# A change to a kernel

A Trainium2 kernel in raw Bass. Each change is traced through the code before it is run; then its result is given, and at the end why.

## The inputs

From the reference program:

~~~python
kernel_name = 'mk_gnn_resnorm_d1_gnn_r8_5acdc9'
~~~

The reference program's inputs, by name, type and shape:

~~~text
x: float32 [12500, 256]
src: int32 [200000]
dst: int32 [200000]
L0_gnn_Wk: float32 [256, 256]
L0_gnn_bk: float32 [256]
L0_gnn_Wq: float32 [256, 256]
L0_gnn_bq: float32 [256]
L0_gnn_Wv: float32 [256, 256]
L0_gnn_bv: float32 [256]
L0_gnn_Wa: float32 [256, 256]
L0_gnn_ba: float32 [256]
L0_gnn_rel_att: float32 [8, 32, 32]
L0_gnn_rel_msg: float32 [8, 32, 32]
L0_gnn_rel_pri: float32 [8]
L0_gnn_skip: float32 []
~~~

## The kernel

This version passes the check below. Parts that the changes do not touch are left out, as marked.

~~~python
from contextlib import ExitStack
import math
import concourse.bass as bass
from concourse import mybir
ALU = mybir.AluOpType
ACT = mybir.ActivationFunctionType
AX = mybir.AxisListType
F32 = mybir.dt.float32
I32 = mybir.dt.int32
P = 128
G = 17
C = P * G
BIG = 1e30
FAR = float(1 << 22)
EPS = 1e-5
PAIRS = [(g, min(2, G - g)) for g in range(0, G, 2)]
NQ = len(PAIRS)
TGROUPS = [(g, min(4, G - g)) for g in range(0, G, 4)]
NT = len(TGROUPS)
class Chunk:
    def __init__(self, turn, off):
        self.turn, self.off, self.par = turn, off, off % 2
    def done(self, per=1, credit=0, back=0):
        return self.turn * (2 * per) + ((self.off + 1) * per + credit - back)
    def landed(self, per=16):
        return self.turn * per + (self.off // 2 + 1) * per
    def number(self):
        return self.turn * 2 + self.off
    def next(self):
        return Chunk(self.turn, self.off + 1)
    def prev(self):
        return Chunk(self.turn, self.off - 1)
def gnn_program(nc, x, src, dst, Wk, bk, Wq, bq, Wv, bv, Wa, ba, rel_att, rel_msg, rel_pri, skip, out):
    N, D = x.shape
    E = src.shape[0]
    H, DK, _ = rel_att.shape
    HPB = P // DK
    assert D == 2 * P and H * DK == D and H == 8
    W = -(-N // P)
    ROWS = 125
    RC = E // ROWS
    assert ROWS * RC == E and W + 1 <= P
    J = E // C + 1
    SM = 2 * ((W + J + 6) // 2)
    WC = H * (DK + 1)
    WX = WC + H + 1
    assert SM <= 512
    TAIL = 16 * (-(-(4 * C + 16) // 16))
    EP = 1 + E + TAIL
    NPAIR = -(-N // (2 * P))
    PL = NPAIR // 2
    assert NPAIR == 2 * PL + 1
    with ExitStack() as ctx:
        def sb(name, shape, dt=F32):
            return ctx.enter_context(nc.sbuf_tensor(name, shape, dt))
        def sem(name):
            return ctx.enter_context(nc.semaphore(name))
        kv_dram = nc.dram_tensor("kv_rows", (N, 2 * D), F32, kind="Internal").ap()
        src_pad = nc.dram_tensor("src_pad", (EP,), I32, kind="Internal").ap()
        dst_pad = nc.dram_tensor("dst_pad", (EP,), I32, kind="Internal").ap()
        bank = [ctx.enter_context(nc.psum_tensor(f"bank{i}", [P, 512], F32)) for i in range(8)]
# ... lines 62 to 67 left out
        TAILT = ps_small[0:H, 0:P]
        HEADT = ps_small[0:H, P:2 * P]
        CARRYT = [ps_small[:, (k + 2) * P:(k + 3) * P] for k in range(2)]
        NMAX = ps_agg[:, WC:WX]
# ... lines 72 to 83 left out
        bab = sb("bab", [P, D])
        skc = sb("skc", [P, 5])
# ... lines 86 to 132 left out
        xw = sb("xw", [P, 2, D])
        xwT = sb("xwT", [P, D])
        qf = sb("qf", [P, 2, D])
        res = sb("res", [P, 2, D])
# ... lines 137 to 149 left out
        state = sb("state", [P, H, DK + 1])
        part = sb("part", [P, H, DK + 1])
        cell = sb("cell", [P, 16])
        zz = sb("zz", [P, 2, H])
        tn = sb("tn", [P, D])
        tT = sb("tT", [P, D])
        yy = sb("yy", [P, D])
        scratch = sb("scratch", [P, D])
        eps_c = sb("eps_c", [P, 1])
        ln = sb("ln", [P, 9])
        outb = sb("outb", [P, 2, D])
        wts_in = sem("wts_in")
        row_in = sem("row_in")
        drow_in = sem("drow_in")
        pads_in = sem("pads_in")
        consts = sem("consts")
        idm = sem("idm")
        rz = sem("rz")
        pool_step = sem("pool_step")
# ... lines 169 to 185 left out
        idx_in = sem("idx_in")
        xw_in = [sem("xw_in0"), sem("xw_in1")]
        e1_done = sem("e1_done")
        gat = [[sem(f"gat{b}_{q}") for q in range(NQ)] for b in range(2)]
        q_edge = sem("q_edge")
        q_used = sem("q_used")
        oh_dist = sem("oh_dist")
        oh_ready = sem("oh_ready")
        oh_T = sem("oh_T")
        oh_Tc = sem("oh_Tc")
        mask_T = sem("mask_T")
        win_T = sem("win_T")
        win_Tc = sem("win_Tc")
        win_q = sem("win_q")
        q_done = sem("q_done")
        res_done = sem("res_done")
        masks_ready = sem("masks_ready")
        tail_ready = sem("tail_ready")
        tail_T = sem("tail_T")
        across_ready = sem("across_ready")
        carry_T = sem("carry_T")
        d_ready = sem("d_ready")
        ex_ready = sem("ex_ready")
        dab_ready = sem("dab_ready")
        ab_ready = sem("ab_ready")
        w_ready = sem("w_ready")
        agg_done = sem("agg_done")
        agg_read = sem("agg_read")
        tn_ready = sem("tn_ready")
        tn_T = sem("tn_T")
        tn_Tc = sem("tn_Tc")
        y_mm = sem("y_mm")
        yy_ready = sem("yy_ready")
        ln_step = sem("ln_step")
        rs_ready = sem("rs_ready")
        fin_done = sem("fin_done")
        out_done = sem("out_done")
        dstep = sem("dstep")
        def bc(ap, axis, n):
            shape = list(ap.shape)
            return ap.unsqueeze(axis).to_broadcast(shape[:axis] + [n] + shape[axis:])
        def heads(ap):
            dims = " ".join("abc"[:len(ap.shape) - 1])
            return ap.rearrange(f"{dims} (h d) -> {dims} h d", h=H)
        def turns(eng):
            eng.wait_ge(tables, 1)
            return eng.value_load(cnt_i[0:1, 0:1], min_val=1, max_val=SM // 2 - 1)
        N_WTS = 16 * (4 + 4 + HPB + 1 + 2 * HPB)
        N_CONST = 12
        def rows2(t, base):
            d = t.shape[1]
            return bass.AP(t.tensor, base, [[2 * d, P], [d, 2], [1, d]])
        def rows1(t, base):
            return bass.AP(t.tensor, base, [[t.shape[1], P], [1, t.shape[1]]])
        block = ctx.enter_context(nc.Block())
        @block.sync
        def _(sp):
            sp.dma_start(row1[0:1, 0:ROWS], bass.AP(dst.tensor, 0, [[RC, 1], [RC, ROWS]]),
                         allow_slow_non_contiguous=True).then_inc(row_in, 16)
            for k, wm in enumerate((Wk, Wv, Wq, Wa)):
                sp.dma_start(wl[:, k], wm.rearrange("(a p) i -> p a i", p=P)).then_inc(wts_in, 16)
            for k, bm in enumerate((bk, bv, bq, ba)):
                sp.dma_start(bcol[:, k], bm.rearrange("(a p) -> p a", p=P),
                             allow_slow_non_contiguous=True).then_inc(wts_in, 16)
            for q in range(HPB):
                sp.dma_start(pcol[DK * q:DK * q + DK, :],
                             bass.AP(rel_pri.tensor, q, [[0, DK], [HPB, 2]]),
                             allow_slow_non_contiguous=True).then_inc(wts_in, 16)
            sp.dma_start(skc[:, 0:1], bass.AP(skip.tensor, 0, [[0, P], [1, 1]])).then_inc(wts_in, 16)
            sp.wait_ge(rz, 1)
            for k, rm in enumerate((rel_att, rel_msg)):
# ... lines 257 to 267 left out
            def load_tile(t, base):
                sp.wait_ge(x_T, t.done())
                sp.dma_start(xt[:, t.par], rows2(x, base)).then_inc(x_in[t.par], 16)
            def store_tile(t, base):
                sp.wait_ge(kv_add, t.done(credit=2))
                sp.dma_start(rows2(kv_dram, base), kvs[:, t.par]).then_inc(kv_out[t.par], 16)
            STEP = 2 * P * D
# ... lines 275 to 289 left out
            def load_chunk(c, s):
# ... lines 291 to 293 left out
                sp.wait_ge(e1_done, c.done())
                sp.nop(nofuse=True)
                sp.dma_start(dst_l[:, c.par], bass.AP(dst_pad.tensor, first, [[G, P], [1, G + 2]]))\
                    .then_inc(idx_in, 16)
                sp.dma_start(src_l[:, c.par], bass.AP(src_pad.tensor, second, [[G, P], [1, G]]))\
                    .then_inc(idx_in, 16)
                sp.wait_ge(res_done, c.done())
                sp.nop(nofuse=True)
                sp.dma_start(xw[:, c.par], rows1(x, node)).then_inc(xw_in[c.par], 16)
            def store_window(c, s):
                node = sp.value_load(nb_i[0:1, bass.ds(s, 1)], min_val=0, max_val=(N - P) * D)
                sp.wait_ge(fin_done, c.done(credit=1))
                sp.nop(nofuse=True)
                sp.wait_ge(out_done, c.done(per=16, credit=32))
                sp.nop(nofuse=True)
                sp.dma_start(rows1(out, node), outb[:, c.par]).then_inc(out_done, 16)
            load_chunk(Chunk(0, 0), 0)
            load_chunk(Chunk(0, 1), 1)
            with sp.Fori(0, n) as i:
                for b in range(2):
                    c = Chunk(i, b)
                    load_chunk(c.next().next(), 2 * i + b + 2)
                    store_window(c.prev(), 2 * i + b)
            store_window(Chunk(n, -1), 2 * n)
            sp.wait_ge(out_done, n * 32 + 48)
            sp.nop(nofuse=True)
        @block.gpsimd
        def _(pool):
            step = [0]
            def after(ins):
                step[0] += 1
                ins.then_inc(pool_step, 1)
                pool.wait_ge(pool_step, step[0])
# ... lines 327 to 333 left out
            pool.iota(thr[:, 0:1], pattern=[[0, 1]], base=0, channel_multiplier=P,
                      allow_small_or_imprecise_dtypes=True).then_inc(consts, 1)
            pool.iota(thr[:, 1:2], pattern=[[0, 1]], base=0, channel_multiplier=1,
                      allow_small_or_imprecise_dtypes=True).then_inc(consts, 1)
            pool.iota(iota_s[:, :], pattern=[[1, SM]], base=0, channel_multiplier=0,
                      allow_small_or_imprecise_dtypes=True).then_inc(consts, 1)
            pool.iota(iota_c[:, :], pattern=[[C, J]], base=C, channel_multiplier=0,
                      allow_small_or_imprecise_dtypes=True).then_inc(consts, 1)
            pool.iota(iota_n[:, :], pattern=[[1, P]], base=0, channel_multiplier=0,
                      allow_small_or_imprecise_dtypes=True).then_inc(consts, 1)
            after(pool.memset(lower[:, :], 1.0))
            pool.affine_select(out=lower[:, :], in_=lower[:, :], compare_op=ALU.is_gt, fill=0.0,
# ... lines 346 to 371 left out
            def gather(c):
                pool.wait_ge(e1_done, c.done(credit=1))
                pool.nop(nofuse=True)
                for q, (g0, gn) in enumerate(PAIRS):
                    pool.wait_ge(w_ready, c.done(per=NQ, credit=q + 1, back=NQ))
                    pool.nop(nofuse=True)
                    for g in range(g0, g0 + gn):
                        pool.indirect_dma_start(
                            out=kv[:, c.par, g, :], out_offset=None, in_=kv_dram,
                            in_offset=bass.IndirectOffsetOnAxis(ap=gidx[:, c.par, g:g + 1], axis=0),
                            bounds_check=last_row, oob_is_err=False).then_inc(gat[c.par][q], 16)
            gather(Chunk(0, 0))
            with pool.Fori(0, n) as i:
                for b in range(2):
                    gather(Chunk(i, b).next())
        @block.tensor
        def _(pe):
            pe.wait_ge(wts_in, N_WTS)
            pe.wait_ge(consts, N_CONST)
            pe.wait_ge(fold_in, 1)
            for k in range(4):
                for a in range(2):
                    r = rfold[:, k, a] if k < 3 else ident[:, :]
                    for kh in range(2):
                        nc.tensor.matmul(bank[2 * k][:, kh * D + a * P:kh * D + (a + 1) * P],
                                         wl[:, k, a, kh * P:(kh + 1) * P], r, start=True, stop=True)
                    last = nc.tensor.matmul(bank[2 * k + 1][:, a * P:(a + 1) * P], bwide[:, k, a], r,
                                            start=True, stop=True)
                last.then_inc(fold_mm, 1)
            pe.wait_ge(fold_cp, 4)
            pe.wait_ge(tab_in, 1)
            nc.tensor.matmul(bank[0][:, 0:ROWS], ones[0:1, :], rowf[0:1, 0:ROWS], start=True, stop=True)\
                .then_inc(tab_mm, 1)
            pe.wait_ge(tab_in, 2)
            nc.tensor.matmul(bank[1][:, 0:1], diff[:, :], tcol[:, 2:3], start=True, stop=True).then_inc(tab_mm, 1)
            pe.wait_ge(tab_in, 3)
            nc.tensor.matmul(bank[2][:, 0:1], lower[0:W, :], tcol[0:W, 4:5], start=True, stop=True)
# ... lines 409 to 414 left out
            def project(t):
                pe.wait_ge(x_in[t.par], t.landed())
                pe.wait_ge(x_Tc, t.done())
                for j in range(2):
# ... lines 419 to 436 left out
            def window_q_T(c):
                pe.wait_ge(xw_in[c.par], c.landed())
                pe.wait_ge(q_done, c.done(credit=1))
                for kh in range(2):
                    last = nc.tensor.transpose(ps_win[:, kh * P:(kh + 1) * P], xw[:, c.par, kh * P:(kh + 1) * P],
                                               ident[:, :])
                last.then_inc(win_T, 1)
            def window_q_mm(c):
                pe.wait_ge(win_Tc, c.done())
                for kh in range(2):
                    last = nc.tensor.matmul(ps_win[:, D:2 * D], xwT[:, kh * P:(kh + 1) * P], wq[:, kh],
                                            start=(kh == 0), stop=(kh == 1))
                last.then_inc(win_q, 1)
            def spread_q(c, q):
                if q == 0:
                    pe.wait_ge(q_done, c.done(credit=2))
                pe.wait_ge(q_used, c.done(per=NQ, credit=q + 1, back=NQ))
                g0, gn = PAIRS[q]
                if g0 % 4 == 0:
                    pe.wait_ge(oh_Tc, c.done(per=NT, credit=2 + g0 // 4 + 1, back=NT))
                for g in range(g0, g0 + gn):
                    last = nc.tensor.matmul(ps_q[(c.par + q) % 2][:, (g - g0) * D:(g - g0 + 1) * D],
                                            onehotT[:, c.par, g], qf[:, c.par], start=True, stop=True)
                last.then_inc(q_edge, 1)
            def transpose_onehots(c, t):
                g0, gn = TGROUPS[t]
                pe.wait_ge(oh_ready, c.done(per=NT, credit=t + 1, back=NT))
                if t == NT - 1:
                    pe.wait_ge(masks_ready, c.done())
                pe.wait_ge(oh_Tc, c.done(per=NT, credit=t + 1, back=NT))
                for g in range(g0, g0 + gn):
                    last = nc.tensor.transpose(ps_t[(c.par + t) % 2][:, (g - g0) * P:(g - g0 + 1) * P],
                                               onehot[:, c.par, g], ident[:, :])
                if t == NT - 1:
                    for m in range(2):
                        last = nc.tensor.transpose(ps_t[(c.par + t) % 2][0:H, (m + 2) * P:(m + 3) * P],
                                                   mlc[:, m], ident[:, :])
                last.then_inc(oh_T, 1)
            def finish_T(c):
                pe.wait_ge(tn_ready, c.done(credit=1))
                for kh in range(2):
                    last = nc.tensor.transpose(ps_fin[:, kh * P:(kh + 1) * P], tn[:, kh * P:(kh + 1) * P],
                                               ident[:, :])
                last.then_inc(tn_T, 1)
            def finish_mm(c):
                pe.wait_ge(tn_Tc, c.done(credit=1))
                for kh in range(2):
                    last = nc.tensor.matmul(ps_fin[:, D:2 * D], tT[:, kh * P:(kh + 1) * P], wa[:, kh],
                                            start=(kh == 0), stop=(kh == 1))
                last.then_inc(y_mm, 1)
            def aggregate(c, q):
                pe.wait_ge(w_ready, c.done(per=NQ, credit=NQ + q + 1))
                g0, gn = PAIRS[q]
                for g in range(g0, g0 + gn):
                    last = nc.tensor.matmul(ps_agg[:, 0:WX], onehot[:, c.par, g], wv[:, g],
                                            start=(g == 0), stop=(g == G - 1))
                last.then_inc(agg_done, 1)
            c0 = Chunk(0, 0)
            window_q_T(c0)
            window_q_mm(c0)
            window_q_T(c0.next())
            window_q_mm(c0.next())
            for t in range(NT):
                transpose_onehots(c0, t)
            for t in range(3):
                transpose_onehots(c0.next(), t)
            for q in range(NQ):
                spread_q(c0, q)
            n = turns(pe)
            with pe.Fori(0, n) as i:
                for b in range(2):
                    c = Chunk(i, b)
                    prev, next1, next2 = c.prev(), c.next(), c.next().next()
                    spread_q(next1, 0)
                    spread_q(next1, 1)
                    pe.wait_ge(tail_ready, c.done())
                    nc.tensor.transpose(TAILT, bmax[:, :, G - 1], ident[:, :])
                    nc.tensor.transpose(HEADT, bmax[:, :, 0], ident[:, :]).then_inc(tail_T, 1)
                    transpose_onehots(next1, 3)
                    pe.wait_ge(across_ready, c.done())
                    nc.tensor.transpose(CARRYT[0], xs[:, 0:P], ident[:, :])
                    nc.tensor.transpose(CARRYT[1], ys[:, 1:P + 1], ident[:, :]).then_inc(carry_T, 1)
                    transpose_onehots(next1, 4)
                    finish_T(prev)
                    pe.wait_ge(agg_read, c.done())
                    for q in range(NQ):
                        aggregate(c, q)
                        if q == 0:
                            finish_mm(prev)
                        if q + 2 < NQ:
                            spread_q(next1, q + 2)
                        if q == 5:
                            window_q_T(next2)
                        if q == 6:
                            transpose_onehots(next2, 0)
                        if q == 7:
                            window_q_mm(next2)
                            transpose_onehots(next2, 1)
                    transpose_onehots(next2, 2)
            finish_T(Chunk(n, -1))
            finish_mm(Chunk(n, -1))
        @block.scalar
        def _(act):
            act.wait_ge(wts_in, N_WTS)
            nc.scalar.activation(skc[:, 1:2], skc[:, 0:1], ACT.Exp, scale=-1.0).then_inc(skip_exp, 1)
            def copy_xT(t):
                act.wait_ge(x_T, t.done(credit=2))
                act.wait_ge(kv_mm, t.done())
                nc.scalar.activation(xT[:, t.par], bank[0][:, :], ACT.Copy).then_inc(x_Tc, 1)
            with act.Fori(0, PL) as i:
                for b in range(2):
                    copy_xT(Chunk(i, b))
            copy_xT(Chunk(PL, 0))
            def copy_xwT(c):
                act.wait_ge(win_T, c.done())
                nc.scalar.activation(xwT[:, :], ps_win[:, 0:D], ACT.Copy).then_inc(win_Tc, 1)
            def copy_onehotT(c, t):
                g0, gn = TGROUPS[t]
                act.wait_ge(oh_T, c.done(per=NT, credit=t + 1, back=NT))
                src_bank = ps_t[(c.par + t) % 2]
                if t == NT - 1:
                    nc.scalar.activation(mlT[:, c.par], src_bank[0:H, 2 * P:4 * P], ACT.Copy).then_inc(mask_T, 1)
                nc.scalar.activation(onehotT[:, c.par, g0:g0 + gn].rearrange("p g k -> p (g k)"),
                                     src_bank[:, 0:gn * P], ACT.Copy).then_inc(oh_Tc, 1)
            def one_hots(c, t):
                g0, gn = TGROUPS[t]
                for g in range(g0, g0 + gn):
                    last = nc.scalar.activation(onehot[:, c.par, g], iota_n[:, :], ACT.Abs,
                                                bias=rel[:, c.par, g + 1:g + 2])
                last.then_inc(oh_dist, 1)
                act.wait_ge(oh_dist, c.done(per=NT, credit=t + 1, back=NT))
                group = onehot[:, c.par, g0:g0 + gn].rearrange("p g k -> p (g k)")
                nc.scalar.activation(group, group, ACT.Relu, scale=-1.0, bias=ones[:, 0:1]).then_inc(oh_ready, 1)
            def copy_tT(c):
                act.wait_ge(tn_T, c.done(credit=1))
                nc.scalar.activation(tT[:, :], ps_fin[:, 0:D], ACT.Copy).then_inc(tn_Tc, 1)
            def statistics(c):
                act.wait_ge(yy_ready, c.done(credit=1))
                nc.scalar.activation(scratch[:, :], yy[:, :], ACT.Copy, accum_out=ln[:, 0:1]).then_inc(ln_step, 1)
                act.wait_ge(ln_step, c.done(per=4, credit=1))
                nc.scalar.activation(ln[:, 1:2], ln[:, 0:1], ACT.Copy, scale=-1.0 / D).then_inc(ln_step, 1)
                act.wait_ge(ln_step, c.done(per=4, credit=2))
                nc.scalar.activation(scratch[:, :], yy[:, :], ACT.Square, bias=ln[:, 1:2],
                                     accum_out=ln[:, 2:3]).then_inc(ln_step, 1)
                act.wait_ge(ln_step, c.done(per=4, credit=3))
                nc.scalar.activation(ln[:, 3:4], ln[:, 2:3], ACT.Ln, bias=eps_c[:, :], scale=1.0 / D)\
                    .then_inc(ln_step, 1)
                act.wait_ge(ln_step, c.done(per=4, credit=4))
                nc.scalar.activation(ln[:, 4:5], ln[:, 3:4], ACT.Exp, scale=-0.5).then_inc(rs_ready, 1)
            def merge_factors(c):
                act.wait_ge(dab_ready, c.done(credit=1))
                nc.scalar.activation(ab[:, :, :], dab[:, :, :], ACT.Exp).then_inc(ab_ready, 1)
            def weights(c):
                act.wait_ge(d_ready, c.done())
                nc.scalar.activation(heads(wv[:, :, 0:WC])[:, :, :, DK], dexp[:, :, :], ACT.Exp)\
                    .then_inc(ex_ready, 1)
            c0 = Chunk(0, 0)
            copy_xwT(c0)
            copy_xwT(c0.next())
            act.wait_ge(e1_done, c0.done(credit=1))
            for t in range(NT):
                one_hots(c0, t)
                copy_onehotT(c0, t)
            act.wait_ge(e1_done, c0.next().done(credit=1))
            one_hots(c0.next(), 0)
            copy_onehotT(c0.next(), 0)
            one_hots(c0.next(), 1)
            copy_onehotT(c0.next(), 1)
            one_hots(c0.next(), 2)
            n = turns(act)
            with act.Fori(0, n) as i:
                for b in range(2):
                    c = Chunk(i, b)
                    prev, next1, next2 = c.prev(), c.next(), c.next().next()
                    def next_one_hots(c, t):
                        last_q = min(2 * t + 2, NQ)
                        act.wait_ge(agg_done, c.done(per=NQ, credit=last_q, back=NQ))
                        one_hots(c, t)
                    next_one_hots(next1, 3)
                    merge_factors(prev)
                    next_one_hots(next1, 4)
                    copy_onehotT(next1, 2)
                    weights(c)
                    copy_onehotT(next1, 3)
                    copy_tT(prev)
                    copy_onehotT(next1, 4)
                    statistics(prev)
                    act.wait_ge(e1_done, next2.done(credit=1))
                    next_one_hots(next2, 0)
                    next_one_hots(next2, 1)
                    copy_onehotT(next2, 0)
                    copy_xwT(next2)
                    next_one_hots(next2, 2)
                    copy_onehotT(next2, 1)
            merge_factors(Chunk(n, -1))
            copy_tT(Chunk(n, -1))
            statistics(Chunk(n, -1))
        @block.vector
        def _(v):
            step = [0]
            def after(ins):
                step[0] += 1
                ins.then_inc(dve_setup, 1)
                v.wait_ge(dve_setup, step[0])
            v.wait_ge(consts, N_CONST)
            v.wait_ge(wts_in, N_WTS)
            v.wait_ge(rz, 1)
# ... lines 644 to 670 left out
            after(v.tensor_tensor(tcol[:, 0:1], tcol[:, 0:1], tcol[:, 1:2], ALU.add))
            v.memset(outb[:, :, :], 0.0).then_inc(tab_in, 1)
            v.wait_ge(tab_mm, 1)
            after(v.tensor_scalar(cmp[:, 0:ROWS], bank[0][:, 0:ROWS], tcol[:, 0:1], None, ALU.is_lt))
# ... lines 675 to 686 left out
            after(v.tensor_reduce(tcol[:, 11:12], cmp[:, 0:J], AX.X, ALU.add))
            v.tensor_scalar(tcol[:, 4:5], tcol[:, 11:12], 1.0, None, ALU.add).then_inc(tab_in, 1)
            v.wait_ge(tab_mm, 3)
            v.wait_ge(tab_in, 3)
# ... lines 691 to 704 left out
            after(v.tensor_copy(cnt_i[0:1, 0:1], tcol[0:1, 14:15]))
            v.memset(yy[:, :], 0.0).then_inc(tab_in, 1)
            v.wait_ge(tab_mm, 4)
            after(v.tensor_copy(nb_t[:, :], bank[3][:, 0:SM]))
# ... lines 709 to 711 left out
            after(v.memset(nb_i[0:1, 0:1], 0))
            after(v.tensor_scalar(nb_i[0:1, 1:SM + 1], nb_t[0:1, :], float(D), None, ALU.mult))
            after(v.memset(nw_t[:, :], -3 * BIG))
            after(v.tensor_tensor(nw_t[:, 1:SM], nb_t[:, 1:SM], nb_t[:, 0:SM - 1], ALU.is_equal))
            after(v.tensor_scalar(nw_t[:, 1:SM], nw_t[:, 1:SM], 3 * BIG, -3 * BIG, ALU.mult, ALU.add))
            after(v.memset(runs[:, :, :], -BIG))
            after(v.memset(nwc[:, :], 0.0))
            after(v.memset(eps_c[:, :], EPS))
            after(v.memset(mrun[:, :], -BIG))
            after(v.memset(state[:, :, :], 0.0))
            after(v.memset(ab[:, :, :], 0.0))
            after(v.memset(res[:, :, :], 0.0))
            for k, (s, by) in enumerate(((x_T, 2), (x_Tc, 1), (kv_mm, 2), (kv_out[0], 16), (kv_out[1], 16),
                          (kv_add, 2), (e1_done, 1), (q_done, 2), (res_done, 2), (out_done, 32), (w_ready, 2 * NQ), (q_used, 2),
                          (oh_Tc, 2), (agg_done, 2 * NQ))):
                v.memset(cell[:, k:k + 1], 0.0).then_inc(s, by)
            v.memset(cell[:, 15:16], 0.0).then_inc(tables, 1)
            def add_bias(t):
                v.wait_ge(kv_mm, t.done(credit=2))
                v.wait_ge(kv_out[t.par], t.landed())
                for j in range(2):
                    last = v.tensor_tensor(kvs[:, t.par, j], bank[2 + 2 * t.par + j][:, :], bkv[:, :], ALU.add)
                last.then_inc(kv_add, 1)
            with v.Fori(0, PL) as i:
# ... lines 736 to 738 left out
            def lapped(ins):
                count[0] += 1
                ins.then_inc(dstep, 1)
                return count[0]
            def settle(c, k):
                v.wait_ge(dstep, c.done(per=K_DVE, credit=STEPS0 + k, back=K_DVE))
            def dlink(c, ins):
                settle(c, lapped(ins))
            mark = {}
            def edges_a(c):
                v.wait_ge(idx_in, c.done(per=32))
                mark["nbc"] = lapped(v.tensor_copy(nbc[:, :], nb_t[:, bass.ds(c.number(), 1)]))
            def edges_b(c, at):
                settle(at, mark["nbc"])
                mark["rel"] = lapped(v.tensor_scalar(rel[:, c.par], dst_l[:, c.par], nbc[:, :], -1.0,
                                                     ALU.subtract, ALU.mult))
            def edges_c(c, at):
                settle(at, mark["rel"])
                mark["off_w"] = lapped(v.tensor_scalar(off_w[:, :], rel[:, c.par, 1:G + 1], -float(P), FAR,
                                                       ALU.is_le, ALU.mult))
            def edges_d(c, at):
                settle(at, mark["off_w"])
                v.tensor_tensor(gidx[:, c.par], off_w[:, :], src_l[:, c.par], ALU.add).then_inc(e1_done, 1)
            def edges_in(c, at):
                edges_a(c)
                edges_b(c, at)
                edges_c(c, at)
                edges_d(c, at)
            def window_start(c):
                lapped(v.tensor_copy(nwc[:, c.par:c.par + 1], nw_t[:, bass.ds(c.number(), 1)]))
            def masks_a(c):
                p = c.par
                lapped(v.tensor_scalar(headm[:, p, 0], rel[:, p, 1:G + 1], rel[:, p, 1:2], BIG, ALU.is_equal, ALU.mult))
                lapped(v.tensor_scalar(headm[:, p, 1], rel[:, p, 1:G + 1], rel[:, p, G:G + 1], BIG,
                                       ALU.is_equal, ALU.mult))
                mark["same"] = lapped(v.tensor_tensor(same[:, :], rel[:, p, 1:G + 2], rel[:, p, 0:G + 1],
                                                      ALU.is_equal))
            def masks_b(at):
                settle(at, mark["same"])
                mark["ends"] = lapped(v.tensor_tensor(same[:, 0:G + 1:G], same[:, 0:G + 1:G], ends[:, :], ALU.mult))
            def masks_c(c, at):
                settle(at, mark["ends"])
                lapped(v.tensor_scalar(lastedge[:, c.par], same[:, 1:G + 1], -1.0, 1.0, ALU.mult, ALU.add))
                mark["msk"] = lapped(v.tensor_scalar(msk[:, :], same[:, :], BIG, -BIG, ALU.mult, ALU.add))
            def masks_d(c, at):
                settle(at, mark["msk"])
                lapped(v.tensor_scalar(link[:, :], msk[:, 0:G + 1:G], -BIG, None, ALU.add))
                lapped(v.tensor_reduce(one_run[:, :], msk[:, 1:G], AX.X, ALU.min))
                mark["runs"] = lapped(v.tensor_copy(runs[:, c.par, 0:H * G].rearrange("p (h g) -> p h g", h=H)[:, :, 1:G],
                                                    bc(msk[:, 1:G], 1, H)))
            def masks_e(c, at):
                settle(at, mark["runs"])
                lapped(v.tensor_tensor(headm[:, c.par], headm[:, c.par], bc(link[:, :], 2, G), ALU.add))
                v.tensor_scalar(mlc[:, :, :], bc(msk[:, 0:G + 1:G], 2, H), one_run[:, :], None, ALU.add)\
                    .then_inc(masks_ready, 1)
            def window_q_in(c):
                v.wait_ge(win_q, c.done())
                v.tensor_tensor(qf[:, c.par], ps_win[:, D:2 * D], bqb[:, :], ALU.add).then_inc(q_done, 1)
            def residual(c):
                v.wait_ge(xw_in[c.par], c.landed())
                v.scalar_tensor_tensor(out=res[:, c.par], in0=xw[:, c.par], scalar=skc[:, 4:5], in1=bab[:, :],
                                       op0=ALU.mult, op1=ALU.add).then_inc(res_done, 1)
            def multiply(c, q):
                g0, gn = PAIRS[q]
                v.wait_ge(gat[c.par][q], c.landed(per=16 * gn))
                v.wait_ge(q_edge, c.done(per=NQ, credit=q + 1, back=NQ))
                v.tensor_tensor(prod[:, q % 3, 0:gn], kv[:, c.par, g0:g0 + gn, 0:D],
                                ps_q[(c.par + q) % 2][:, 0:gn * D].rearrange("p (g d) -> p g d", d=D),
                                ALU.mult).then_inc(q_used, 1)
            def scores(c, q):
                g0, gn = PAIRS[q]
                v.wait_ge(q_used, c.done(per=NQ, credit=2 + q + 1, back=NQ))
                return lapped(v.tensor_reduce(score[:, :, g0:g0 + gn].rearrange("p h g -> p g h"),
                                              prod[:, q % 3, 0:gn].rearrange("p g (h d) -> p g h d", d=DK),
                                              AX.X, ALU.add))
            def merge_maxima_a(c):
                v.wait_ge(agg_done, c.done(per=NQ, credit=2 * NQ))
                lapped(v.tensor_scalar(m4[:, 1], mrun[:, :], nwc[:, c.par:c.par + 1], None, ALU.add))
                mark["pres"] = lapped(v.tensor_scalar(pres[:, :], NMAX[:, H:H + 1], BIG, -BIG, ALU.mult, ALU.add))
            def merge_maxima_b(at):
                settle(at, mark["pres"])
                dlink(at, v.tensor_scalar(m4[:, 0], NMAX[:, 0:H], pres[:, :], None, ALU.add))
                dlink(at, v.tensor_tensor(mrun[:, :], m4[:, 0], m4[:, 1], ALU.max))
                v.tensor_tensor(dab[:, 0], m4[:, 1], mrun[:, :], ALU.subtract)
                v.tensor_tensor(dab[:, 1], m4[:, 0], mrun[:, :], ALU.subtract).then_inc(dab_ready, 1)
            def merge_a(c):
                v.wait_ge(ab_ready, c.done(credit=1))
                lapped(v.tensor_tensor(state[:, :, :], state[:, :, :], bc(ab[:, 0], 2, DK + 1), ALU.mult))
                v.tensor_tensor(part[:, :, :], heads(ps_agg[:, 0:WC]), bc(ab[:, 1], 2, DK + 1), ALU.mult)\
                    .then_inc(agg_read, 1)
            def merge_b(c, at):
                v.wait_ge(agg_read, c.done(credit=1))
                mark["state"] = lapped(v.tensor_tensor(state[:, :, :], state[:, :, :], part[:, :, :], ALU.add))
            def merge_c(at):
                settle(at, mark["state"])
                mark["zz"] = lapped(v.scalar_tensor_tensor(out=zz[:, 0], in0=state[:, :, DK], scalar=0.0,
                                                           in1=state[:, :, DK], op0=ALU.is_equal, op1=ALU.add))
            def merge_d(at):
                settle(at, mark["zz"])
                mark["1/zz"] = lapped(v.reciprocal(zz[:, 1], zz[:, 0]))
            def merge_e(at):
                settle(at, mark["1/zz"])
                v.tensor_tensor(tn[:, :].rearrange("p (h d) -> p h d", h=H), state[:, :, 0:DK],
                                bc(zz[:, 1], 2, DK), ALU.mult).then_inc(tn_ready, 1)
            def weigh(c, q):
                g0, gn = PAIRS[q]
                if q == 0:
                    v.wait_ge(ex_ready, c.done())
                w4 = heads(wv[:, g0:g0 + gn, 0:WC])
                v.tensor_tensor(w4[:, :, :, 0:DK],
                                kv[:, c.par, g0:g0 + gn, D:2 * D].rearrange("p g (h d) -> p g h d", d=DK),
                                bc(w4[:, :, :, DK], 3, DK), ALU.mult).then_inc(w_ready, 1)
            def finish(c):
                v.wait_ge(y_mm, c.done(credit=1))
                v.wait_ge(out_done, c.done(per=16, credit=16))
                v.scalar_tensor_tensor(out=yy[:, :], in0=ps_fin[:, D:2 * D], scalar=skc[:, 3:4],
                                       in1=res[:, c.par], op0=ALU.mult, op1=ALU.add).then_inc(yy_ready, 1)
            def normalise_a(c):
                v.wait_ge(rs_ready, c.done(credit=1))
                lapped(v.tensor_scalar(ln[:, 5:6], ln[:, 2:3], 1.0 / D, EPS, ALU.mult, ALU.add))
                mark["r2"] = lapped(v.tensor_tensor(ln[:, 6:7], ln[:, 4:5], ln[:, 4:5], ALU.mult))
            def normalise_b(at):
                settle(at, mark["r2"])
                mark["vr2"] = lapped(v.scalar_tensor_tensor(out=ln[:, 7:8], in0=ln[:, 6:7], scalar=-0.5,
                                                            in1=ln[:, 5:6], op0=ALU.mult, op1=ALU.mult))
            def normalise_c(at):
                settle(at, mark["vr2"])
                mark["rstd"] = lapped(v.scalar_tensor_tensor(out=ln[:, 8:9], in0=ln[:, 7:8], scalar=1.5,
                                                             in1=ln[:, 4:5], op0=ALU.add, op1=ALU.mult))
            def normalise_d(c, at):
                settle(at, mark["rstd"])
                v.tensor_scalar(outb[:, c.par], yy[:, :], ln[:, 1:2], ln[:, 8:9], ALU.add, ALU.mult)\
                    .then_inc(fin_done, 1)
            def flat(t):
                return t.rearrange("p h g -> p (h g)")
            def back(t, width, first, n, rows=None):
                return bass.AP(t, first, [[width, rows or t.shape[0]], [-1, n]])
            def maxima(c, at):
                b, prev = c.par, c.prev()
                forward = lapped(v.tensor_tensor_scan(flat(fmax[:, :, :]), runs[:, b, 0:H * G],
                                                      flat(score[:, :, :]), -BIG, ALU.add, ALU.max))
                merge_maxima_a(prev)
                settle(at, forward)
                v.tensor_tensor_scan(back(bmax, H * G, H * G - 1, H * G),
# ... lines 883 to 917 left out
            edges_in(c0, c0)
            edges_in(c0.next(), c0)
            window_start(c0)
            for c in (c0, c0.next()):
                masks_a(c)
                masks_b(c0)
                masks_c(c, c0)
                masks_d(c, c0)
                if c.off == 1:
                    v.wait_ge(mask_T, c0.done())
                masks_e(c, c0)
                window_q_in(c)
            residual(c0)
            def score_groups(c, at, before, between):
                reduced = []
                for q in range(NQ):
                    before(q)
                    if q >= 3:
                        settle(at, reduced[q - 3])
                    multiply(c, q)
                    between(q)
                    if q >= 1:
                        reduced.append(scores(c, q - 1))
                settle(at, scores(c, NQ - 1))
            score_groups(c0, c0, lambda q: None, lambda q: None)
            K_DVE, STEPS0 = 39, count[0]
            n = turns(v)
            with v.Fori(0, n) as i:
                for b in range(2):
                    c = Chunk(i, b)
                    prev, next1, next2 = c.prev(), c.next(), c.next().next()
                    count[0] = 0
                    maxima(c, c)
                    def before(q):
                        weigh(c, q)
                        if q == 0:
                            edges_a(next2)
                        if q == 1:
                            edges_c(next2, c)
                            masks_a(next2)
                        if q == 2:
                            masks_c(next2, c)
                            finish(prev)
                        if q == 3:
                            masks_e(next2, c)
                        if q == 4:
                            v.wait_ge(yy_ready, c.done())
                            residual(next1)
                        if q == 7:
                            normalise_b(c)
                        if q == 8:
                            normalise_d(prev, c)
                    def between(q):
                        if q == 0:
                            edges_b(next2, c)
                            window_start(next1)
                        if q == 1:
                            edges_d(next2, c)
                            masks_b(c)
                        if q == 2:
                            masks_d(next2, c)
                        if q == 6:
                            normalise_a(prev)
                        if q == 7:
                            normalise_c(c)
                        if q == 8:
                            window_q_in(next2)
                    score_groups(next1, c, before, between)
                    assert count[0] == K_DVE, count
            end = Chunk(n, -1)
            at = Chunk(n, 0)
            count[0] = 0
            merge_maxima_a(end)
            merge_maxima_b(at)
            merge_a(end)
            merge_b(end, at)
            merge_c(at)
            merge_d(at)
            merge_e(at)
            finish(end)
            normalise_a(end)
            normalise_b(at)
            normalise_c(at)
            normalise_d(end, at)
NAMES = ["x", "src", "dst", "L0_gnn_Wk", "L0_gnn_bk", "L0_gnn_Wq", "L0_gnn_bq", "L0_gnn_Wv", "L0_gnn_bv",
         "L0_gnn_Wa", "L0_gnn_ba", "L0_gnn_rel_att", "L0_gnn_rel_msg", "L0_gnn_rel_pri", "L0_gnn_skip"]
def kernel(**inputs):
    import numpy as np
    import concourse.bacc as bacc
    from concourse.bass_utils import run_bass_kernel_spmd
    nc = bacc.Bacc("TRN2", target_bir_lowering=False, num_devices=1)
    arrays, args = {}, []
    for name in NAMES:
        a = np.ascontiguousarray(inputs[name])
        a = a.reshape(1) if a.ndim == 0 else a
        arrays[name] = a
        args.append(nc.dram_tensor(name, a.shape, mybir.dt.from_np(a.dtype), kind="ExternalInput").ap())
    out = nc.dram_tensor("result", arrays["x"].shape, F32, kind="ExternalOutput").ap()
    gnn_program(nc, *args, out)
    return run_bass_kernel_spmd(nc, [arrays], core_ids=[0]).results[0]["result"]
~~~

## The check

Each version is built for the chip and then run in the instruction-level simulator with its race detector on. The run must end, and the outputs must be finite and agree with the reference within bounds. A version can fail by a data race, a semaphore race, a deadlock, NaN or inf, wrong values, a read of memory that it has not written, or a refusal by the build. The simulator fills memory that was never written with NaN and refuses most reads of bytes that still belong to an earlier tile.

## Change 1, to the kernel above

~~~diff
--- before.py
+++ after.py
@@ -156,7 +156,7 @@
         yy = sb("yy", [P, D])
         scratch = sb("scratch", [P, D])
         eps_c = sb("eps_c", [P, 1])
-        ln = sb("ln", [P, 9])
+        ln = sb("ln", [P, 10])
         outb = sb("outb", [P, 2, D])
         wts_in = sem("wts_in")
         row_in = sem("row_in")
@@ -198,6 +198,7 @@
         win_Tc = sem("win_Tc")
         win_q = sem("win_q")
         q_done = sem("q_done")
+        x_scaled = sem("x_scaled")
         res_done = sem("res_done")
         masks_ready = sem("masks_ready")
         tail_ready = sem("tail_ready")
@@ -218,6 +219,7 @@
         yy_ready = sem("yy_ready")
         ln_step = sem("ln_step")
         rs_ready = sem("rs_ready")
+        norm_ready = sem("norm_ready")
         fin_done = sem("fin_done")
         out_done = sem("out_done")
         dstep = sem("dstep")
@@ -302,7 +304,7 @@
                 sp.dma_start(xw[:, c.par], rows1(x, node)).then_inc(xw_in[c.par], 16)
             def store_window(c, s):
                 node = sp.value_load(nb_i[0:1, bass.ds(s, 1)], min_val=0, max_val=(N - P) * D)
-                sp.wait_ge(fin_done, c.done(credit=1))
+                sp.wait_ge(fin_done, c.done(credit=2))
                 sp.nop(nofuse=True)
                 sp.wait_ge(out_done, c.done(per=16, credit=32))
                 sp.nop(nofuse=True)
@@ -380,10 +382,19 @@
                             out=kv[:, c.par, g, :], out_offset=None, in_=kv_dram,
                             in_offset=bass.IndirectOffsetOnAxis(ap=gidx[:, c.par, g:g + 1], axis=0),
                             bounds_check=last_row, oob_is_err=False).then_inc(gat[c.par][q], 16)
+            def residual(c):
+                pool.wait_ge(xw_in[c.par], c.landed())
+                pool.wait_ge(fin_done, c.done())
+                pool.nop(nofuse=True)
+                pool.tensor_scalar(res[:, c.par], xw[:, c.par], skc[:, 4:5], None, ALU.mult).then_inc(x_scaled, 1)
+                pool.wait_ge(x_scaled, c.done())
+                pool.nop(nofuse=True)
+                pool.tensor_tensor(res[:, c.par], res[:, c.par], bab[:, :], ALU.add).then_inc(res_done, 1)
             gather(Chunk(0, 0))
             with pool.Fori(0, n) as i:
                 for b in range(2):
                     gather(Chunk(i, b).next())
+                    residual(Chunk(i, b))
         @block.tensor
         def _(pe):
             pe.wait_ge(wts_in, N_WTS)
@@ -502,13 +513,12 @@
                 transpose_onehots(c0.next(), t)
             for q in range(NQ):
                 spread_q(c0, q)
+            spread_q(c0.next(), 0)
             n = turns(pe)
             with pe.Fori(0, n) as i:
                 for b in range(2):
                     c = Chunk(i, b)
                     prev, next1, next2 = c.prev(), c.next(), c.next().next()
-                    spread_q(next1, 0)
-                    spread_q(next1, 1)
                     pe.wait_ge(tail_ready, c.done())
                     nc.tensor.transpose(TAILT, bmax[:, :, G - 1], ident[:, :])
                     nc.tensor.transpose(HEADT, bmax[:, :, 0], ident[:, :]).then_inc(tail_T, 1)
@@ -517,21 +527,22 @@
                     nc.tensor.transpose(CARRYT[0], xs[:, 0:P], ident[:, :])
                     nc.tensor.transpose(CARRYT[1], ys[:, 1:P + 1], ident[:, :]).then_inc(carry_T, 1)
                     transpose_onehots(next1, 4)
+                    spread_q(next1, 1)
                     finish_T(prev)
                     pe.wait_ge(agg_read, c.done())
                     for q in range(NQ):
                         aggregate(c, q)
-                        if q == 0:
-                            finish_mm(prev)
                         if q + 2 < NQ:
                             spread_q(next1, q + 2)
+                        if q == 1:
+                            finish_mm(prev)
                         if q == 5:
                             window_q_T(next2)
-                        if q == 6:
                             transpose_onehots(next2, 0)
                         if q == 7:
                             window_q_mm(next2)
                             transpose_onehots(next2, 1)
+                    spread_q(next2, 0)
                     transpose_onehots(next2, 2)
             finish_T(Chunk(n, -1))
             finish_mm(Chunk(n, -1))
@@ -590,6 +601,11 @@
                 act.wait_ge(d_ready, c.done())
                 nc.scalar.activation(heads(wv[:, :, 0:WC])[:, :, :, DK], dexp[:, :, :], ACT.Exp)\
                     .then_inc(ex_ready, 1)
+            def layer_norm(c):
+                act.wait_ge(norm_ready, c.done(credit=1))
+                act.wait_ge(out_done, c.done(per=16, credit=16))
+                nc.scalar.activation(outb[:, c.par], yy[:, :], ACT.Identity, scale=ln[:, 8:9], bias=ln[:, 9:10])\
+                    .then_inc(fin_done, 1)
             c0 = Chunk(0, 0)
             copy_xwT(c0)
             copy_xwT(c0.next())
@@ -628,9 +644,11 @@
                     copy_xwT(next2)
                     next_one_hots(next2, 2)
                     copy_onehotT(next2, 1)
+                    layer_norm(prev)
             merge_factors(Chunk(n, -1))
             copy_tT(Chunk(n, -1))
             statistics(Chunk(n, -1))
+            layer_norm(Chunk(n, -1))
         @block.vector
         def _(v):
             step = [0]
@@ -723,7 +741,7 @@
             after(v.memset(res[:, :, :], 0.0))
             for k, (s, by) in enumerate(((x_T, 2), (x_Tc, 1), (kv_mm, 2), (kv_out[0], 16), (kv_out[1], 16),
                           (kv_add, 2), (e1_done, 1), (q_done, 2), (res_done, 2), (out_done, 32), (w_ready, 2 * NQ), (q_used, 2),
-                          (oh_Tc, 2), (agg_done, 2 * NQ))):
+                          (oh_Tc, 2), (agg_done, 2 * NQ), (fin_done, 1))):
                 v.memset(cell[:, k:k + 1], 0.0).then_inc(s, by)
             v.memset(cell[:, 15:16], 0.0).then_inc(tables, 1)
             def add_bias(t):
@@ -794,10 +812,6 @@
             def window_q_in(c):
                 v.wait_ge(win_q, c.done())
                 v.tensor_tensor(qf[:, c.par], ps_win[:, D:2 * D], bqb[:, :], ALU.add).then_inc(q_done, 1)
-            def residual(c):
-                v.wait_ge(xw_in[c.par], c.landed())
-                v.scalar_tensor_tensor(out=res[:, c.par], in0=xw[:, c.par], scalar=skc[:, 4:5], in1=bab[:, :],
-                                       op0=ALU.mult, op1=ALU.add).then_inc(res_done, 1)
             def multiply(c, q):
                 g0, gn = PAIRS[q]
                 v.wait_ge(gat[c.par][q], c.landed(per=16 * gn))
@@ -850,7 +864,8 @@
                                 bc(w4[:, :, :, DK], 3, DK), ALU.mult).then_inc(w_ready, 1)
             def finish(c):
                 v.wait_ge(y_mm, c.done(credit=1))
-                v.wait_ge(out_done, c.done(per=16, credit=16))
+                v.wait_ge(res_done, c.done(credit=2))
+                v.wait_ge(fin_done, c.done(credit=1))
                 v.scalar_tensor_tensor(out=yy[:, :], in0=ps_fin[:, D:2 * D], scalar=skc[:, 3:4],
                                        in1=res[:, c.par], op0=ALU.mult, op1=ALU.add).then_inc(yy_ready, 1)
             def normalise_a(c):
@@ -865,10 +880,9 @@
                 settle(at, mark["vr2"])
                 mark["rstd"] = lapped(v.scalar_tensor_tensor(out=ln[:, 8:9], in0=ln[:, 7:8], scalar=1.5,
                                                              in1=ln[:, 4:5], op0=ALU.add, op1=ALU.mult))
-            def normalise_d(c, at):
+            def normalise_d(at):
                 settle(at, mark["rstd"])
-                v.tensor_scalar(outb[:, c.par], yy[:, :], ln[:, 1:2], ln[:, 8:9], ALU.add, ALU.mult)\
-                    .then_inc(fin_done, 1)
+                v.tensor_tensor(ln[:, 9:10], ln[:, 1:2], ln[:, 8:9], ALU.mult).then_inc(norm_ready, 1)
             def flat(t):
                 return t.rearrange("p h g -> p (h g)")
             def back(t, width, first, n, rows=None):
@@ -927,7 +941,6 @@
                     v.wait_ge(mask_T, c0.done())
                 masks_e(c, c0)
                 window_q_in(c)
-            residual(c0)
             def score_groups(c, at, before, between):
                 reduced = []
                 for q in range(NQ):
@@ -957,16 +970,13 @@
                             masks_a(next2)
                         if q == 2:
                             masks_c(next2, c)
-                            finish(prev)
                         if q == 3:
                             masks_e(next2, c)
-                        if q == 4:
-                            v.wait_ge(yy_ready, c.done())
-                            residual(next1)
+                            finish(prev)
                         if q == 7:
                             normalise_b(c)
                         if q == 8:
-                            normalise_d(prev, c)
+                            normalise_d(c)
                     def between(q):
                         if q == 0:
                             edges_b(next2, c)
@@ -998,7 +1008,7 @@
             normalise_a(end)
             normalise_b(at)
             normalise_c(at)
-            normalise_d(end, at)
+            normalise_d(at)
 NAMES = ["x", "src", "dst", "L0_gnn_Wk", "L0_gnn_bk", "L0_gnn_Wq", "L0_gnn_bq", "L0_gnn_Wv", "L0_gnn_bv",
          "L0_gnn_Wa", "L0_gnn_ba", "L0_gnn_rel_att", "L0_gnn_rel_msg", "L0_gnn_rel_pri", "L0_gnn_skip"]
 def kernel(**inputs):
~~~

### Trace

1. The hunks in order.
- `ln` grows from 9 to 10 columns.
- New semaphores `x_scaled` and `norm_ready`.
- `store_window` waits `fin_done` with credit 2.
- Pool gains `residual(c)`: `xw` times `skc[:, 4:5]` into `res`, then plus `bab`, run after each `gather`.
- PE: `spread_q(c0.next(), 0)` before the loop, `spread_q(next2, 0)` at the trip's end, `spread_q(next1, 1)` after `transpose_onehots(next1, 4)`, `finish_mm` at q 1, `transpose_onehots(next2, 0)` at q 5.
- ACT gains `layer_norm`, writing `outb` at the trip's end and in the tail.
- DVE: a `fin_done` credit of 1, `residual` removed, new waits in `finish`, `normalise_d` writes `ln[:, 9:10]`, `finish` moves to q 3.

2. `fin_done`. The credit is 1 and `layer_norm` starts at chunk -1, so after chunk k it is k+3. `store_window(k)` waits k+2+1 = k+3. `finish(k)` waits k+2, which is `layer_norm(k-1)`; for k = -1 it waits 1, the credit. The write of `yy` therefore follows the previous read. The `cell` columns used are 0 to 14, with 15 kept for `tables`, inside 16.

3. `norm_ready`: `normalise_d(k)` brings it to k+2, and `layer_norm(k)` waits k+2. `ln[:, 9:10]` is written first by `normalise_d`, from `ln[:, 1:2]` (minus the mean) and `ln[:, 8:9]` (settled on `mark["rstd"]`). ACT computes yy*rstd - mean*rstd, the same value. The Trainium skill says the activation takes scale and bias as per-partition pointers, so the operands are legal. `outb`: `out_done` waits 16k+32, which is store k-2, matching two slots. `ln[:, 8:10]` is rewritten for k+1 only after `finish(k+1)`, which waited for `layer_norm(k)`.

4. `res_done`: credit 2, so `residual(k)` gives k+3, and `finish(k)` waits k+3. For k = -1 the wait is 2, and `res[:, 1]` is the memset zero. `residual(k)` overwrites `res[k%2]` after `fin_done` >= k+1, that is `layer_norm(k-2)`, which follows `finish(k-2)`. `x_scaled` reaches k+1 and the wait is k+1, so the Pool read-after-write is guarded. Operands are all SBUF, legal for Pool. `skc` and `bab` have left-out setup; the `fin_done` credit comes late in DVE setup.

5. PE moves. `q_used` is 2 plus multiplies done; spread number g = 9K+q waits g+1, that is multiply g-2, same bank parity. For `spread_q(chunk 1, 0)` before the loop: `q_done` >= 4 (`window_q_in(1)`), `q_used` >= 10 (`multiply(0, 7)`), `oh_Tc` >= 8 (sixth copy plus credit 2). ACT makes seven copies before its loop, (0,0..4), (1,0) and then (1,1). All are reached. In a middle trip `spread_q(next2, 0)` needs `window_q_in(next2)`, run in `between(8)` after `multiply(next1, 8)`, whose spread PE issues at q 6. The order of `q_edge` is unchanged.

6. Is there a cycle? `finish(prev)` at DVE q 3 needs `finish_mm` at PE q 1, which needs `aggregate(c, 1)` and `spread_q(next1, 3)`, hence `multiply(next1, 1)`: earlier. ACT `statistics` then runs, and `one_hots(next2, 0)` needs only aggregate 1, so the transpose at PE q 5 is fed. `layer_norm(prev)` needs `normalise_d` at DVE q 8. Pool `residual(k)` needs the end of ACT trip k-1, and `gather(k+1)` comes ahead of it. SP's `load_chunk(k+2)` needs `residual(k)`; PE needs that load at trip k, q 5. No cycle. Last trip: `residual(2n-1)` gives `res_done` 2n+2, what `finish(end)` waits for.

7. Removed block: the DVE `residual`. What did its place carry? `load_chunk(k)` overwrites `xw[k%2]` after only `sp.wait_ge(res_done, c.done())`, the last guard. `xw[k%2]` is read by the residual of k-2 and also by PE in `window_q_T(k-2)`. Before, `residual(c0)` stood on DVE after `window_q_in(c)`, which waits `win_q`, so `res_done` carried PE's read with it. Does the Pool version?

8. Steady state: `residual(k)` waits `fin_done` >= k+1, that is `layer_norm(k-2)`, at the end of ACT trip k-1, after `copy_xwT(k+1)`, which waited `win_T` for k+1. PE's transposes of chunk k are earlier on PE, and matmuls complete in program order. Ordered. For chunk 1: `fin_done` >= 2 is `layer_norm(-1)`, after `copy_xwT(2)`. Ordered.

9. Chunk 0: `pool.wait_ge(fin_done, c.done())` is >= 1, met by the DVE setup credit alone. The other wait is `xw_in[0]` >= 16, the load itself. Ahead stand `gather(0)` and `gather(1)`, waiting `e1_done` 2 and 3 and `w_ready` at most 18, the credit. `e1_done` 3 comes from `edges_in(c0.next(), c0)`, which DVE runs before any `window_q_in`. So `res_done` reaches 3 with no link from `win_T`, `win_Tc`, `win_q` or `q_done`.

10. `load_chunk(2)` on SP, trip 0, waits `e1_done` >= 3 and `res_done` >= 3, then issues the DMA into `xw[:, 0]`. PE's `window_q_T(0)` reads `xw[:, 0]` after `xw_in[0]` >= 16 and `q_done` >= 2 (the credit). No printed wait puts that read before the write. Three lines of `load_chunk` are left out, as are Pool lines 346 to 371; the names `first`, `second` and `node` must be set there, and the verdict does not rest on guessing a wait. In time PE probably reads well before Pool has issued 34 gathers, so values would likely be right, yet nothing orders the pair.

11. Could this appear as a semaphore fault on `xw_in[0]`? The second increment follows Pool's wait for the first 16, so PE's wait of 16 stays met by the first load. The memory pair is the clear one.

12. Weighing: counts, operands, deadlock and arithmetic close. The remaining fault is the first reuse of `xw[:, 0]`: PE's read of chunk 0 against the DMA for chunk 2, ordered formerly by the place of `residual(c0)` on DVE. Forecast: a data race reported on `xw`, with a pass possible if the detector only sees actual overlap or a left-out line orders the two.

Verdict before the run: it fails with a data race (chance of passing: 30 in 100).

### Result

The version failed with a data race.

~~~text
RaceCondition: Single-core race (core 0)
WRITE(xw) without proper synchronization with prior op READ(xw) which is PE instruction #423, but this WRITE is only synchronized with PE instructions through #422. The current op is SDMA packets on HWDGE queue of SP (qSPDynamicHW) engines 0,1,2,3,4,5,6,7,8,9,10,11,12,13,14,15 (#134 on engine 0).
Prior Instruction I-729 :  PE Matmult wait:S[q_done]>=2 out=[dt.float32@bank7_set:[[512, 128], [1, 128]]] in=[dt.float32@ident_set:[[128, 128], [1, 128]], dt.float32@xw_set:[[512, 128], [1, 128]]] start_tensor_calc=True stop_tensor_calc=True is_transpose=True tile_size=(128, 128) tile_position=(0, 0) 
Current Instruction I-264 :  SP DMACopy out=[dt.float32@xw_set:[[512, 128], [1, 256]], R64[SP_bcreg0_lo:SP_bcreg0_hi]] in=[dt.float32@x_set:R[SP_tmp_262][[256, 128], [1, 256]], R64[SP_bcreg0_lo:SP_bcreg0_hi]] queue=qSPDynamicHW mode=Copy oob_is_err=True cce_op=AluOpType.bypass single_packet=False ant_dge_precooked=True  update:S[xw_in0]+=16
~~~

## Trying a fix

Steps 9 and 10 found it: PE #423 is the `q_done` >= 2 transpose of `window_q_T(0)` reading `xw`; SP's DMA updating `xw_in0` is ordered only through PE #422. Pool's `residual` must carry that read into `res_done`, so it should wait for `window_q_in(c)`.

~~~diff
--- before.py
+++ after.py
@@ -385,4 +385,5 @@
             def residual(c):
                 pool.wait_ge(xw_in[c.par], c.landed())
+                pool.wait_ge(q_done, c.done(credit=2))
                 pool.wait_ge(fin_done, c.done())
                 pool.nop(nofuse=True)
~~~

With the setup credit of 2, `window_q_in(k)` brings `q_done` to k+3, exactly the new wait. It follows `win_q`, hence both PE transposes of chunk k, before Pool raises `res_done`. For chunks 0 and 1 it runs in DVE's prologue, later two trips earlier, so no cycle appears. Later increments follow on the same engine. Left-out setup or a race hidden behind this one remains the risk, and it looks small. Chance of passing: 88 in 100.

The patched version passed the check.

The run confirms that the added wait lets the version pass, though the patched version was not run on a chip. It cures the fault: only residual 0 lacked this order, since for later chunks `fin_done` already implies it. The rest of change 1 stays. What it gives up is small: Pool's first residual can no longer precede `window_q_in(0)`. `sp.wait_ge(q_done, c.done())` before the `xw` load would be another place by the counts, but it was not run.

## Why change 1 failed

Rule, from the code: for the first reload of `xw[:, 0]`, only `sp.wait_ge(res_done, c.done())` among the printed waits can put it behind its readers.

In the passing kernel `residual(c0)` stood on DVE after `window_q_in(c)`, so `res_done` carried PE's reads with it.

By the Trainium skill, unsynchronised access by independent engines is a real hazard. Whether PE could lag behind 34 gathers on a chip is not run and not settled.

The trace in hindsight. The forecast was right. Steps 9 and 10 decided it.

Step 1, "run after each `gather`": false. `gather(Chunk(0, 0))` before the loop has no residual behind it.

Step 6, "needs only aggregate 1": false. ACT also waits `e1_done` for `next2` first; no cycle follows.

Step 7, "after only" the `res_done` wait: false. `e1_done` is waited too, as step 10 says.

Step 10 relied on left-out lines of `load_chunk` and Pool holding no ordering wait; the result settles that. Step 8's claim for later chunks follows from the printed waits and fits the message, whose `q_done` wait of 2 is that of chunk 0. The patched run does not test it, since the added wait covers every chunk.

To carry over. When a buffer's reader moves to another engine and its semaphore guards the buffer's reload, list the waits its old place carried for other readers. Check the first trips separately, where an initial credit meets the new wait.
